# A change to a kernel

A Trainium2 kernel in raw Bass. Each change is traced through the code before it is run; then its result is given, and at the end why.

## The kernel

This version passes the check below. Parts that the changes do not touch are left out, as marked.

~~~python
import math
from contextlib import ExitStack
import concourse.bass as bass
from concourse import mybir
def vit_tower(nc, x, ln1_g, ln1_b, w_proj, b_proj, ln2_g, ln2_b, theta, w_comb, router,
              w_exp, out, slot_x, pair_y):
    f32 = mybir.dt.float32
    f16 = mybir.dt.float16
    bf16 = mybir.dt.bfloat16
    i32 = mybir.dt.int32
    u32 = mybir.dt.uint32
    ALU = mybir.AluOpType
    ACT = mybir.ActivationFunctionType
    AX = mybir.AxisListType.X
    TILES, P, KT, TOKX = x.shape
    TOK = TOKX - 1
    ONE_Q = TOK // 32 * 32
    D = w_proj.shape[1]
    D2 = D - P
    KD = KT * P
    SEQ = 9
    IMGS = TOK // SEQ
    NTOK = out.shape[0]
    LAST = NTOK - (TILES - 1) * TOK
    Q = theta.shape[0]
    HEADS = 12
    DK = Q // HEADS
    HB = 4
    HA = HEADS // HB
    DX = DK + 1
    E, _, EW = w_exp.shape
    HID = 768
    W2 = 2 * HID
    BLK = 256
    STEPS = HID // BLK
    HT = BLK // P
    CHUNK = P
    CHUNKS = (2 * NTOK + E * (CHUNK - 1)) // CHUNK
    ROW = D + (P - D2) + 1
    NP = 8
    PW = EW // NP
    STAGES = 6
    GROUPS = [(0, 3), (3, 5)]
    EPS = 1e-5
    BIG = 512.0
    MAGIC = 1.5 * 2.0 ** 23
    TWO_PI_A = 6.28125
    TWO_PI_B = 2 * math.pi - TWO_PI_A
    RSQRT_SEED = float(0x5F3759DF)
    EARLY = 4
    EARLY_VEC = 22
    def on_pool(n):
        return n >= EARLY_VEC and n % 3 != 2
    def splits(n):
        return sum(on_pool(i) == on_pool(n) for i in range(n + 1))
    def spread(ap, dim, n):
        shape = list(ap.shape)
        shape[dim] = n
        return ap.broadcast_to(shape)
    ctx = ExitStack()
    with ctx:
        def sb(name, shape, dt=f32):
            return ctx.enter_context(nc.sbuf_tensor(name, shape, dt))
        def sem(name):
            return ctx.enter_context(nc.semaphore(name))
        experts = sb("experts", [P, E * EW])
        flat = experts[:, :]
        hi_w = flat.bitcast(f16)
        lo_w = flat.bitcast(bf16)
        at = EARLY * EW
        gw = flat[:, at:at + KT * (D + 1)].rearrange("p (k d) -> p k d", k=KT)
        at += KT * (D + 1)
        xbuf = flat[:, at:at + 2 * KT * TOKX].rearrange("p (b k t) -> p b k t", b=2, k=KT)
        at += 2 * KT * TOKX
        GS = 4
        NG = KT // GS
        sq = flat[:, at:at + 2 * GS * TOK].rearrange("p (b k t) -> p b k t", b=2, k=GS)
        at += 2 * GS * TOK
        ssq = flat[:, at:at + 2 * GS * TOK].rearrange("p (b k t) -> p b k t", b=2, k=GS)
        at += 2 * GS * TOK
        def carve(size, dt=f32):
            nonlocal at
            at += size
            assert at <= E * EW
            return flat[:, at - size:at].bitcast(dt)
        diff = carve(P, i32)
        part = carve(TOK, i32)
# ... lines 88 to 90 left out
        spare_pair = carve(CHUNKS, i32)
        theta_b = carve(Q)
        e_iota_i = carve(E, i32)
        c_iota_i = carve(CHUNKS * E, i32).rearrange("p (c e) -> p c e", e=E)
        m_iota_i = carve(E * TILES, i32).rearrange("p (e t) -> p e t", e=E)
        wraw = flat[:, 2 * EW:2 * EW + KT * D].rearrange("p (k d) -> p k d", k=KT)
        stage = sb("stage", [P, STAGES, PW])
        gcol = sb("gcol", [P, KT])
        bcol = sb("bcol", [P, KT])
# ... lines 100 to 103 left out
        before = sb("before", [P, P], bf16)
# ... lines 105 to 133 left out
        QAB = TILES * 2 * HEADS * 4 * DK // 2
        PRB = HB * HA * TOK
        ANG = 3 * 3 * Q
        shared = sb("shared", [P, QAB + PRB + ANG])
        qab = shared[:, 0:QAB].bitcast(f16).rearrange("p (t s h r d) -> p t s h r d", t=TILES, s=2, h=HEADS, r=4)
        probs = shared[:, QAB:QAB + PRB].rearrange("p (b a t) -> p b a t", b=HB, a=HA)
        csum = h1[:, 0, :]
        c1_row = h1[ONE_Q:TOKX, 1, :]
        pick_one = yy[ONE_Q:TOKX, 0, 0, 0:TOK]
        ang = shared[:, QAB + PRB:QAB + PRB + ANG].rearrange("p (i t q) -> p i t q", i=3, t=3)
        TP = TOK + 1
        qabT = sb("qabT", [P, 2 * HA, TP], f16)
# ... lines 146 to 171 left out
        def reuse_shared(words, dt=f32):
            nonlocal at2
            at2 += words
            assert at2 <= QAB + PRB + ANG
            return shared[:, at2 - words:at2].bitcast(dt)
        xc = reuse_shared(4 * ROW).rearrange("p (j w) -> p j w", j=4)
        x1h = reuse_shared(2 * CHUNK, f16).rearrange("p (j k t) -> p j k t", j=2, k=2)
# ... lines 179 to 185 left out
        BANK = 512
        ps = ctx.enter_context(nc.psum_tensor("ps", [P, 8 * BANK], f32))
        def pcol(b, off, n, rows=P):
            return ps[0:rows, b * BANK + off:b * BANK + off + n]
        Y_BANKS = (3, 6)
        ps_qT = pcol(7, 0, BANK).bitcast(f16)
        def emb_at(t):
            return t * 256 if t < GROUPS[0][1] else 2 * BANK + (t - GROUPS[0][1]) * 256
        def ssq_at(t):
            return (7 * BANK + 400 if t < GROUPS[0][1] else 2 * BANK + 460) + t
        def proj_at(i):
            return i * 256
        w_in = [sem(f"w_in{j}") for j in range(4)]
        x0_in = [sem(f"x0_in{j}") for j in range(4)]
        x_in = [sem("x_in0"), sem("x_in1")]
        gain_in = sem("gain_in")
        bias_in = sem("bias_in")
        consts_in = sem("consts_in")
        stage_in = [sem(f"stage_in{j}") for j in range(STAGES)]
        hi_done = sem("hi_done")
        split_vec = sem("split_vec")
# ... lines 207 to 211 left out
        csum_ready = sem("csum_ready")
        c1_ready = sem("c1_ready")
        c_bcast = sem("c_bcast")
        sq_ready = sem("sq_ready")
        sq_used = sem("sq_used")
        ssq_ready = sem("ssq_ready")
        ssq_done = sem("ssq_done")
        tok_done = sem("tok_done")
        abs_ready = sem("abs_ready")
        cos_ready = sem("cos_ready")
        q_ready = sem("q_ready")
        qhl_ready = sem("qhl_ready")
# ... lines 224 to 261 left out
        vchain = sem("vchain")
        pchain = sem("pchain")
        N_CONSTS = 7 * 16
        KC = KT // 4
        def wait_x(eng, t, j):
            if t == 0:
                eng.wait_ge(x0_in[j], 16)
            else:
                eng.wait_ge(x_in[t % 2], 16 * ((t + 1) // 2))
        def take_rest(eng, ops, n):
            e, j = divmod(n, NP)
            to = 2 * e * EW + j * PW
            eng.wait_ge(hi_done, n + 1)
            ops.tensor_tensor(lo_w[:, to + EW:to + EW + PW], stage[:, n % STAGES, :], hi_w[:, to:to + PW],
                              ALU.subtract).then_inc(split_pool if on_pool(n) else split_vec, 1)
        block = ctx.enter_context(nc.Block())
        @block.sync
        def _(sp):
            def load_x(t):
                if t >= 2:
                    sp.wait_ge(tok_done, t - 1)
                    sp.wait_ge(sq_ready, NG * (t - 1))
                sp.dma_start(xbuf[:, t % 2], x[t]).then_inc(x_in[t % 2], 16)
            def load_piece(n):
                e, j = divmod(n, NP)
                k = n % STAGES
                if n >= STAGES:
                    sp.wait_ge(split_pool if on_pool(n - STAGES) else split_vec, splits(n - STAGES))
                sp.dma_start(stage[:, k, :], w_exp[e, :, j * PW:(j + 1) * PW]).then_inc(stage_in[k], 16)
            sp.dma_start(gcol[:, :], ln1_g).then_inc(gain_in, 16)
            wsrc = w_proj.rearrange("(p k) d -> p k d", p=P)
            for j in range(4):
                ks = slice(j * KC, (j + 1) * KC)
                sp.dma_start(wraw[:, ks, :], wsrc[:, ks, :]).then_inc(w_in[j], 16)
                sp.dma_start(xbuf[:, 0, ks, :], x[0, :, ks, :]).then_inc(x0_in[j], 16)
            sp.dma_start(bcol[:, :], ln1_b).then_inc(bias_in, 16)
            load_x(1)
            for dst, src in ((theta_b, theta), (ln2g_b, ln2_g), (ln2b_b, ln2_b), (bproj_b, b_proj)):
                sp.dma_start(dst[:, :], spread(src.rearrange("(o n) -> o n", o=1), 0, P)).then_inc(consts_in, 16)
            sp.dma_start(wcomb[:, :], w_comb).then_inc(consts_in, 16)
            sp.dma_start(rt1[:, :], router[0:P, :]).then_inc(consts_in, 16)
            sp.dma_start(rt2[:, :], router[P:D, :]).then_inc(consts_in, 16)
            for n in range(0, STAGES):
                load_piece(n)
            load_x(2)
            load_x(3)
            for n in range(STAGES, 14):
                load_piece(n)
            load_x(4)
            sp.wait_ge(pool_consts, 1)
            slots = slot_x.rearrange("(c p) w -> p c w", p=CHUNK)
            sp.dma_start(slots[:, :, 0:ROW - 1], spread(blank[:, :].rearrange("p (o w) -> p o w", o=1), 1, CHUNKS)).then_inc(blank_out, 16)
            sp.dma_start(slots[:, :, ROW - 1:ROW].bitcast(i32), spare_pair[:, :].rearrange("p (c o) -> p c o", o=1),
                         allow_slow_non_contiguous=True).then_inc(blank_out, 16)
            for n in range(14, NP * E):
                load_piece(n)
            sp.wait_ge(scattered, 16 * 2 * TILES)
            def load_chunk(c, j, reuse):
                if reuse:
                    sp.wait_ge(y_out[j % 2], 8 * (c - j) + (16 * (j // 2) - 16))
                sp.dma_start(xc[:, j, :], slot_x[bass.ts(c, CHUNK), :]).then_inc(xc_in[j], 16)
            for j in range(4):
                load_chunk(j, j, False)
            with sp.Fori(1, CHUNKS // 4) as i:
                for j in range(4):
                    load_chunk(4 * i + j, j, True)
            for k in range(2):
                sp.wait_ge(y_out[k], 16 * (CHUNKS // 2))
            for a, n, rows in ((0, TILES - 1, TOK), (TILES - 1, 1, LAST)):
                for k in range(2):
                    r0 = k * NTOK + a * TOK
                    sp.dma_start(got[0:rows, k, a:a + n, :],
                                 pair_y[r0:r0 + n * rows, :].rearrange("(t p) d -> p t d", p=rows)).then_inc(got_in, 16)
            sp.wait_ge(res_ready, TILES)
            for a, n, rows in ((0, TILES - 1, TOK), (TILES - 1, 1, LAST)):
                sp.dma_start(out[a * TOK:a * TOK + n * rows, :].rearrange("(t p) d -> p t d", p=rows),
                             h0[0:rows, a:a + n, :]).then_inc(out_done, 16)
            sp.wait_ge(out_done, 32)
        @block.gpsimd
        def _(pool):
            steps = [0]
            def link(ins):
                steps[0] += 1
                ins.then_inc(pchain, 1)
                pool.wait_ge(pchain, steps[0])
# ... lines 347 to 367 left out
            for t in range(TILES):
                acc = ssq[:, t % 2]
                for j in range(1, NG):
                    n = NG * t + j
                    pool.wait_ge(sq_ready, n + 1)
                    added = (NG - 1) * t + j
                    g.tensor_tensor(acc, acc, sq[:, added % 2], ALU.add).then_inc(sq_used, 1)
                    pool.wait_ge(sq_used, added)
                g.tensor_tensor(acc[:, 0:2], acc[:, 0:2], acc[:, 2:4], ALU.add).then_inc(ssq_ready, 1)
            for n in range(NP * E):
                if on_pool(n):
                    take_rest(pool, g, n)
# ... lines 380 to 394 left out
        def _(sc):
            a = nc.scalar
            def squares(t, j0, j1):
                for j in range(j0, j1):
                    n = NG * t + j
                    wait_x(sc, t, j * GS // KC)
                    if j == 0 and t >= 2:
                        sc.wait_ge(ssq_done, t - 1)
                    if j > 0 and (NG - 1) * t + j > 2:
                        sc.wait_ge(sq_used, (NG - 1) * t + j - 2)
                    dst = ssq[:, t % 2] if j == 0 else sq[:, ((NG - 1) * t + j) % 2]
                    a.activation(dst, xbuf[:, t % 2, j * GS:(j + 1) * GS, 0:TOK], ACT.Square).then_inc(sq_ready, 1)
            def high_part(n):
                e, j = divmod(n, NP)
                to = 2 * e * EW + j * PW
                if n == NP * 2:
                    sc.wait_ge(csum_ready, 1)
                if n == NP * EARLY:
                    sc.wait_ge(tok_done, TILES)
                    sc.wait_ge(ssq_done, TILES)
                    sc.wait_ge(blank_out, 32)
                sc.wait_ge(stage_in[n % STAGES], 16 * (n // STAGES + 1))
                a.copy(hi_w[:, to:to + PW], stage[:, n % STAGES, :]).then_inc(hi_done, 1)
            def cosine(n, dst, src):
                sc.wait_ge(abs_ready, n + 1)
                a.activation(dst, src, ACT.Sin, bias=halfpi[0:TOK, 0:1], scale=-1.0).then_inc(cos_ready, 1)
            def turned(t):
                sc.wait_ge(qT_done, t + 1)
                a.copy(qabT[:, :, 0:TOK], ps_qT[:, 0:2 * HA * TP].rearrange("p (g t) -> p g t", t=TP)[:, :, 0:TOK]).then_inc(qT_ready, 1)
            def attend(t):
                if t == 0:
                    turned(0)
                sc.wait_ge(scores_done, t + 1)
                if t >= 1:
                    sc.wait_ge(pv_done, t)
                a.activation(probs[0:TOK].rearrange("p b a t -> p b (a t)"),
                             ps[0:TOK, 3 * BANK:7 * BANK].rearrange("p (b n) -> p b n", b=HB)[:, :, 0:HA * TOK],
                             ACT.Exp, scale=DK ** -0.5).then_inc(probs_ready, 1)
                if t + 1 < TILES:
                    turned(t + 1)
            def outputs(g):
                t0, t1 = GROUPS[g]
                n = t1 - t0
                sc.wait_ge(oT_done, g + 1)
                a.copy(oT[:, 0:n, :], pcol(1, 0, n * TOK, Q).rearrange("p (t c) -> p t c", t=n)).then_inc(oT_ready, 1)
            def rows(g):
                t0, t1 = GROUPS[g]
                n = t1 - t0
                sc.wait_ge(xn_ready, g + 1)
                sc.wait_ge(xnT_done, g + 1)
                a.copy(xnT[:, 0, 0:n, :], pcol(5, 0, n * TOK).rearrange("p (t c) -> p t c", t=n))
                a.copy(xnT[0:D2, 1, 0:n, :], pcol(6, 0, n * TOK, D2).rearrange("p (t c) -> p t c", t=n)).then_inc(xnT_ready, 1)
                for k in range(2):
                    if k:
                        a.copy(xs[0:TOK, t0:t1, k, 0:D], xs[0:TOK, t0:t1, 0, 0:D])
                    last = a.copy(xs[0:TOK, t0:t1, k, D:ROW - 1], xs[0:TOK, t0:t1, 0, P:D])
                last.then_inc(xs_ready, 1)
            def high_parts(n0, n1):
                for n in range(n0, n1):
                    high_part(n)
            sc.wait_ge(pool_consts, 1)
            squares(0, 0, NG)
            cosine(0, ctheta[0:TOK, :], ang[0:TOK, 0, 0, :])
            squares(1, 0, NG // 2)
            high_parts(0, 3)
            squares(1, NG // 2, NG)
            high_parts(3, 6)
            squares(2, 0, NG // 2)
            sc.wait_ge(tok_done, 2)
            a.copy(c1_row, ps[ONE_Q:TOKX, emb_at(0):emb_at(0) + D]).then_inc(c1_ready, 1)
            high_parts(6, 10)
            squares(2, NG // 2, NG)
            high_parts(10, 12)
            squares(3, 0, NG)
            high_parts(12, 15)
            squares(4, 0, NG)
            cosine(1, ang[0:TOK, 1], ang[0:TOK, 0])
            high_parts(15, 22)
            attend(0)
            high_parts(22, 27)
            attend(1)
            cosine(2, ang[0:TOK, 1, 0:2], ang[0:TOK, 0, 0:2])
            high_parts(27, 32)
            attend(2)
            high_parts(32, 37)
            attend(3)
            outputs(0)
            high_parts(37, 41)
            attend(4)
            high_parts(41, 45)
            rows(0)
            outputs(1)
            high_parts(45, 49)
            rows(1)
            high_parts(49, 52)
            sc.wait_ge(gap_ready, 1)
            a.activation(gexp[:, :], gap[:, :], ACT.Exp).then_inc(gexp_ready, 1)
            high_parts(52, NP * E)
            def silu(n, s):
                sc.wait_ge(gu_done, n + 1)
                if not (isinstance(n, int) and n < 2):
                    sc.wait_ge(hid_ready, n - 1)
                a.activation(act[:, s % 2, :], pcol(s % 3, 0, BLK), ACT.Silu).then_inc(act_ready, 1)
            def hidden_high(n, s):
                sc.wait_ge(hidT_done, n + 1)
                a.copy(hh[:, s % 2], pcol(4 + s % 2, 0, BLK).rearrange("p (h t) -> p h t", h=HT)).then_inc(hh_ready, 1)
            def rows_high(c, j):
                sc.wait_ge(xcT_done, c + 1)
                a.copy(x1h[:, j % 2], pcol(7, 0, 2 * CHUNK).rearrange("p (k t) -> p k t", k=2)).then_inc(xh_ready, 1)
            def round4(first, last, c0, n0):
                for s in range(4 * STEPS):
                    j, r = divmod(s, STEPS)
                    silu(n0 + s, s)
                    if not (first and s == 0):
                        hidden_high(n0 + (s - 1), s - 1)
                    if r == 1 and not (last and j == 3):
                        rows_high(c0 + (j + 1), j + 1)
            rows_high(0, 0)
            round4(True, False, 0, 0)
            with sc.Fori(1, CHUNKS // 4 - 1) as i:
                round4(False, False, 4 * i, i * (4 * STEPS))
            round4(False, True, CHUNKS - 4, (CHUNKS - 4) * STEPS)
            hidden_high(CHUNKS * STEPS - 1, CHUNKS * STEPS - 1)
        @block.vector
        def _(dve):
            v = nc.vector
            steps = [0]
            def link(ins):
                steps[0] += 1
                ins.then_inc(vchain, 1)
                dve.wait_ge(vchain, steps[0])
            def rests(n0, n1):
                for n in range(n0, n1):
                    if not on_pool(n):
                        take_rest(dve, v, n)
            def rsqrt(var, t0, t1):
                vv, y, w = (rs[0:TOK, i, t0:t1] for i in (1, 0, 2))
                link(v.tensor_scalar(vv, var, 1.0, EPS, ALU.mult, ALU.add))
                link(v.tensor_scalar(rsi[0:TOK, t0:t1], vv.bitcast(i32), -0.5, RSQRT_SEED, ALU.mult, ALU.add))
                at = rsi[0:TOK, t0:t1].bitcast(f32)
                for _ in range(3):
                    link(v.scalar_tensor_tensor(w, at, -0.5, at, ALU.mult, ALU.mult))
                    link(v.tensor_tensor(w, w, vv, ALU.mult))
                    link(v.scalar_tensor_tensor(y, w, 1.5, at, ALU.add, ALU.mult))
                    at = y
            def normalize(dst, src, t0, t1):
                for t in range(t0, t1):
                    last = v.bn_stats(bns[0:TOK, t, :], src(t))
                link(last)
                for t in range(t0, t1):
                    last = v.bn_aggr(mv[0:TOK, t, :], bns[0:TOK, t, :])
                link(last)
                rsqrt(mv[0:TOK, t0:t1, 1], t0, t1)
                for t in range(t0, t1):
                    d = dst(t)
                    last = v.tensor_scalar(d, src(t)[:, 0:d.shape[1]], mv[0:TOK, t, 0:1], rs[0:TOK, 0, t:t + 1], ALU.subtract, ALU.mult)
                return last
            def reduce_angle(src, dst):
                link(v.tensor_scalar(dst(0), src, 1 / (2 * math.pi), MAGIC, ALU.mult, ALU.add))
                v.tensor_scalar(dst(1), dst(0), MAGIC, -TWO_PI_A, ALU.subtract, ALU.mult)
                link(v.tensor_scalar(dst(2), dst(0), MAGIC, -TWO_PI_B, ALU.subtract, ALU.mult))
                link(v.tensor_tensor(dst(0), dst(1), src, ALU.add))
                link(v.tensor_tensor(dst(1), dst(0), dst(2), ALU.add))
                v.scalar_tensor_tensor(dst(0), dst(1), -1.0, dst(1), ALU.mult, ALU.max).then_inc(abs_ready, 1)
            dve.wait_ge(gain_in, 16)
            v.memset(gw[:, :, D:D + 1], 1.0)
            for j in range(4):
                dve.wait_ge(w_in[j], 16)
                ks = slice(j * KC, (j + 1) * KC)
                v.tensor_tensor(gw[:, ks, 0:D], wraw[:, ks, :], spread(gcol[:, ks].rearrange("p (k o) -> p k o", o=1), 2, D),
                                ALU.mult).then_inc(gw_ready, 1)
            dve.wait_ge(pool_consts, 1)
            v.tensor_scalar(ident[:, :], diff[:, :], 0.0, None, ALU.is_equal)
            v.tensor_scalar(ident_h[:, :], diff[:, :], 0.0, None, ALU.is_equal)
            v.tensor_scalar(before[:, :], diff[:, :], 0.0, None, ALU.is_lt)
            img = imgd[:, :, :].rearrange("p i r -> p (i r)")
            v.tensor_scalar(mask_f[:, 0, :], img, 0.0, None, ALU.is_equal)
            link(v.tensor_scalar(mask_f[:, 1, :], img, 0.0, BIG, ALU.is_equal, ALU.mult))
            v.scalar_tensor_tensor(mask[:, 0, :], part[:, :], float(IMGS), mask_f[:, 0, :], ALU.is_equal, ALU.add)
            link(v.tensor_scalar(mask_f[:, 2, :], part[:, :], float(IMGS), -BIG, ALU.is_equal, ALU.mult))
            v.tensor_tensor(mask[:, 1, :], mask_f[:, 2, :], mask_f[:, 1, :], ALU.add)
            v.tensor_copy(e_iota[:, :], e_iota_i[:, :])
            v.tensor_copy(c_iota[:, :, :], c_iota_i[:, :, :])
            v.tensor_copy(m_iota[:, :, :], m_iota_i[:, :, :])
            v.tensor_scalar(pick_one, part[ONE_Q:TOKX, :], float(TOK - ONE_Q), None, ALU.is_equal)
            v.memset(either[:, TILES, :], 0.0)
            v.memset(topf[:, :, :], 0.0)
            v.memset(top[:, :, :], 0.0)
            v.tensor_scalar(valid[:, :], validi[:, :], float(NTOK), None, ALU.is_lt).then_inc(vec_consts, 1)
            dve.wait_ge(vec_consts, 1)
            dve.wait_ge(consts_in, N_CONSTS)
            reduce_angle(theta_b[0:TOK, :], lambda i: ang[0:TOK, i, 0, :])
            dve.wait_ge(bias_in, 16)
            link(v.tensor_tensor(wraw, wraw, spread(bcol[:, :].rearrange("p (k o) -> p k o", o=1), 2, D), ALU.mult))
            v.tensor_reduce(csum, wraw.rearrange("p k d -> p d k"), AX, ALU.add).then_inc(csum_ready, 1)
            rests(0, 12)
            dve.wait_ge(c_bcast, 1)
            v.tensor_copy(c1[0:TOK, :], pcol(6, 0, D, TOK))
            link(v.tensor_tensor(c2[:, :], pcol(6, D, D), bproj_b[:, :], ALU.add))
            def front(g):
                t0, t1 = GROUPS[g]
                n = t1 - t0
                dve.wait_ge(tok_done, t1)
                dve.wait_ge(ssq_done, t1)
                nm, msq, var = (small[0:TOK, i, t0:t1] for i in range(3))
                emb = ps[0:TOK, emb_at(t0):emb_at(t0) + n * 256].rearrange("p (t c) -> p t c", c=256)
                link(v.tensor_scalar(nm, emb[:, :, D], -1.0 / KD, None, ALU.mult))
                link(v.tensor_tensor(msq, nm, nm, ALU.mult))
                link(v.scalar_tensor_tensor(var, ps[0:TOK, ssq_at(t0):ssq_at(t0) + n], 1.0 / KD, msq, ALU.mult, ALU.subtract))
                rsqrt(var, t0, t1)
                for t in range(t0, t1):
                    last = v.scalar_tensor_tensor(y0[0:TOK, t, :], c1[0:TOK, :], small[0:TOK, 0, t:t + 1], emb[:, t - t0, 0:D], ALU.mult, ALU.add)
                link(last)
                for t in range(t0, t1):
                    last = v.scalar_tensor_tensor(y1[0:TOK, t, :], y0[0:TOK, t, :], rs[0:TOK, 0, t:t + 1], c2[0:TOK, :], ALU.mult, ALU.add)
                link(last)
                link(normalize(lambda t: y0[0:TOK, t, :], lambda t: y1[0:TOK, t, :], t0, t1))
                row = lambda w: spread(w[0:TOK, :].rearrange("p (o d) -> p o d", o=1), 1, n)
                link(v.tensor_tensor(y1[0:TOK, t0:t1, :], y0[0:TOK, t0:t1, :], row(ln2g_b), ALU.mult))
                link(v.tensor_tensor(h0[0:TOK, t0:t1, :], y1[0:TOK, t0:t1, :], row(ln2b_b), ALU.add))
                link(normalize(lambda t: y0[0:TOK, t, 0:Q], lambda t: h0[0:TOK, t, :], t0, t1))
                reduce_angle(y0[0:TOK, t0:t1, 0:Q], lambda i: ang[0:TOK, i, 0:n, :])
                dve.wait_ge(cos_ready, g + 2)
                qg = qx[0:TOK, t0:t1, :, 0:DK]
                v.tensor_tensor(qg, ang[0:TOK, 1, 0:n, :].rearrange("p t (h d) -> p t h d", d=DK),
                                spread(ctheta[0:TOK, :].rearrange("p (o h d) -> p o h d", o=1, d=DK), 1, n), ALU.mult).then_inc(q_ready, 1)
                dve.wait_ge(q_ready, g + 1)
                if g:
                    dve.wait_ge(qab_ready, t0)
                link(v.tensor_copy(qh[0:TOK, 0, 0:n, :].rearrange("p t (h d) -> p t h d", d=DK), qg))
                v.tensor_tensor(qh[0:TOK, 1, 0:n, :].rearrange("p t (h d) -> p t h d", d=DK), qg,
                                qh[0:TOK, 0, 0:n, :].rearrange("p t (h d) -> p t h d", d=DK), ALU.subtract).then_inc(qhl_ready, 1)
                dve.wait_ge(qhl_ready, g + 1)
                for t in range(n):
                    for side in range(2):
                        for part_n in range(2):
                            src = spread(qh[0:TOK, part_n, t, :].rearrange("p (h o d) -> p h o d", o=1, d=DK), 2, 2)
                            dst = qab[0:TOK, t0 + t, side]
                            dst = dst[:, :, part_n:4:2, :] if side == 0 else dst[:, :, 2 * part_n:2 * part_n + 2, :]
                            last = v.tensor_copy(dst, src)
                    last.then_inc(qab_ready, 1)
            def weighed(g):
                t0, t1 = GROUPS[g]
                n = t1 - t0
                dve.wait_ge(pv_done, t1)
                pv = pcol(2 * g, 0, n * HEADS * DX, TOK).rearrange("p (h d) -> p h d", d=DX)
                rd = rden[0:TOK, 0:n, :].rearrange("p t h -> p (t h)")
                link(v.reciprocal(rd, pv[:, :, DK]))
                v.tensor_tensor(o[0:TOK, 0:n, :].rearrange("p t (h d) -> p (t h) d", d=DK), pv[:, :, 0:DK],
                                spread(rd.rearrange("p (h o) -> p h o", o=1), 2, DK), ALU.mult).then_inc(o_ready, 1)
            def normed(g):
                t0, t1 = GROUPS[g]
                n = t1 - t0
                dve.wait_ge(proj_done, g + 1)
                link(v.tensor_tensor(h1[0:TOK, t0:t1, :], h0[0:TOK, t0:t1, :],
                                     ps[0:TOK, proj_at(0):proj_at(n)].rearrange("p (t c) -> p t c", c=256)[:, :, 0:D], ALU.add))
                normalize(lambda t: xs[0:TOK, t, 0, 0:D], lambda t: h1[0:TOK, t, :], t0, t1).then_inc(xn_ready, 1)
            def choose():
                dve.wait_ge(logits_done, 2)
                link(v.tensor_copy(logit[0:TOK, :, :], pcol(7, 0, TILES * E, TOK).rearrange("p (t e) -> p t e", e=E)))
                for t in range(TILES):
                    last = v.max(top[0:TOK, t, :], logit[0:TOK, t, :])
                link(last)
                for t in range(TILES):
                    last = v.max_index(topi[0:TOK, t, :], top[0:TOK, t, :], logit[0:TOK, t, :])
                link(last)
                link(v.tensor_copy(topf[0:TOK, :, :], topi[0:TOK, :, :]))
            front(0)
            rests(12, 22)
            front(1)
            rests(22, 32)
            weighed(0)
            rests(32, 37)
            normed(0)
            rests(37, 41)
            weighed(1)
            rests(41, 45)
            normed(1)
            rests(45, 49)
            choose()
            v.tensor_tensor(gap[:, :], top[:, :, 1], top[:, :, 0], ALU.subtract).then_inc(gap_ready, 1)
            eb = spread(e_iota[:, :].rearrange("p (o e) -> p o e", o=1), 1, TILES)
            vb = spread(valid[:, :].rearrange("p (t o) -> p t o", o=1), 2, E)
            v.tensor_tensor(hot[:, 0], eb, spread(topf[:, :, 0:1], 2, E), ALU.is_equal)
            link(v.tensor_tensor(hot[:, 1], eb, spread(topf[:, :, 1:2], 2, E), ALU.is_equal))
            link(v.tensor_tensor(posm[:, 0], hot[:, 0], hot[:, 1], ALU.add))
            v.tensor_tensor(either[:, 0:TILES, :], posm[:, 0], vb, ALU.mult).then_inc(either_ready, 1)
            dve.wait_ge(ranks_done, 1)
            te = TILES * E
            link(v.tensor_copy(place[:, :, :].rearrange("p t e -> p (t e)"), pcol(6, 0, te + E)))
            link(v.tensor_tensor(full[:, :, :], spread(place[:, TILES, :].rearrange("p (e o) -> p e o", o=1), 2, TILES), m_iota[:, :, :], ALU.is_gt))
            link(v.tensor_reduce(nch[:, 0, :], full[:, :, :], AX, ALU.add))
            link(v.tensor_tensor_scan(nch[:, 1, :], ones[:, 0:E], nch[:, 0, :], 0.0, ALU.mult, ALU.add))
            ends = nch[:, 1, :]
            link(v.tensor_tensor(base[:, :], ends, nch[:, 0, :], ALU.subtract))
            link(v.scalar_tensor_tensor(place[:, 0:TILES, :], spread(base[:, :].rearrange("p (o e) -> p o e", o=1), 1, TILES),
                                        float(CHUNK), place[:, 0:TILES, :], ALU.mult, ALU.add))
            for k in range(2):
                last = v.tensor_tensor(posm[:, k], hot[:, k], place[:, 0:TILES, :], ALU.mult)
            link(last)
            link(v.tensor_reduce(posf[:, :, :], posm[:, :, :, :], AX, ALU.add))
            v.tensor_copy(posi[:, :, :], posf[:, :, :]).then_inc(pos_ready, 1)
            link(v.tensor_tensor(cmp[:, :, :], c_iota[:, :, :], spread(ends.rearrange("p (o e) -> p o e", o=1), 1, CHUNKS), ALU.is_ge))
            link(v.tensor_reduce(cexp[:, :, :].rearrange("p a c -> p (a c)"), cmp[:, :, :], AX, ALU.add))
            link(v.scalar_tensor_tensor(cexp[:, :, :], cexp[:, :, :], float(E - 1), pow8[:, :, :], ALU.min, ALU.mult))
            link(v.tensor_reduce(words[:, :], cexp[:, :, :], AX, ALU.add))
            v.tensor_copy(wordsi[:, :], words[:, :]).then_inc(words_ready, 1)
            dve.wait_ge(gexp_ready, 1)
            link(v.tensor_scalar(wsel[:, 2, :], gexp[:, :], 1.0, None, ALU.add))
            link(v.reciprocal(wsel[:, 0, :], wsel[:, 2, :]))
            link(v.tensor_tensor(wsel[:, 1, :], wsel[:, 0, :], gexp[:, :], ALU.mult))
            rests(49, NP * E)
            def gate(n, s):
                dve.wait_ge(act_ready, n + 1)
                if not (isinstance(n, int) and n < 2):
                    dve.wait_ge(hidT_done, n - 1)
                v.tensor_tensor(hid[:, s % 2, :], act[:, s % 2, :], pcol(s % 3, BLK, BLK), ALU.mult).then_inc(hid_ready, 1)
            def hidden_low(n, s):
                dve.wait_ge(hh_ready, n + 1)
                v.tensor_tensor(hl[:, s % 2], pcol(4 + s % 2, 0, BLK).rearrange("p (h t) -> p h t", h=HT), hh[:, s % 2],
                                ALU.subtract).then_inc(hidT_ready, 1)
            def rows_low(c, j):
                dve.wait_ge(xh_ready, c + 1)
                v.tensor_tensor(x1l[:, j % 2, :], pcol(7, 0, CHUNK), x1h[:, j % 2, 0, :], ALU.subtract)
                v.tensor_tensor(x1h[D2:P, j % 2, 1, :], ps[D2:P, 7 * BANK + CHUNK:7 * BANK + 2 * CHUNK], x1h[D2:P, j % 2, 1, :],
                                ALU.subtract).then_inc(xcT_ready, 1)
            def finish(c, j, reuse):
                dve.wait_ge(down_done, c + 1)
                if reuse:
                    dve.wait_ge(y_out[j % 2], 8 * (c - j) + 16 * (j // 2))
                v.tensor_copy(yc[:, j % 2, :], pcol(Y_BANKS[j % 2], 0, D)).then_inc(y_ready, 1)
            def round4(first, last, c0, n0):
                for s in range(4 * STEPS):
                    j, r = divmod(s, STEPS)
                    gate(n0 + s, s)
                    if not (first and s == 0):
                        hidden_low(n0 + (s - 1), s - 1)
                    if r == 1 and not (last and j == 3):
                        rows_low(c0 + (j + 1), j + 1)
                    if r == 2 and not (first and j == 0):
                        if j == 0:
                            dve.wait_ge(down_done, c0)
                            dve.wait_ge(y_out[1], 8 * c0 - 16)
                            v.tensor_copy(yc[:, 1, :], pcol(Y_BANKS[1], 0, D)).then_inc(y_ready, 1)
                        else:
                            finish(c0 + (j - 1), j - 1, not (first and j - 1 < 2))
            rows_low(0, 0)
            round4(True, False, 0, 0)
# ... lines 743 to 756 left out
        def _(pe):
            mm = nc.tensor.matmul
            tr = nc.tensor.transpose
            def embed(t, k0, k1):
                m = TOKX if t == 0 else TOK
                dst = ps[0:m, emb_at(t):emb_at(t) + D + 1]
                for k in range(k0, k1):
                    if k % KC == 0 and (t == 0 or k == 0):
                        wait_x(pe, t, k // KC)
                        if t == 0:
                            pe.wait_ge(gw_ready, k // KC + 1)
                    last = mm(dst, xbuf[:, t % 2, k, 0:m], gw[:, k, :], start=k == 0, stop=k == KT - 1)
                if k1 == KT:
                    last.then_inc(tok_done, 1)
            def square_sum(t):
                pe.wait_ge(ssq_ready, t + 1)
                for i in range(2):
                    last = mm(ps[0:TOK, ssq_at(t):ssq_at(t) + 1], ssq[:, t % 2, i, :], ones[:, 0:1], start=i == 0, stop=i == 1)
                last.then_inc(ssq_done, 1)
            def turn_queries(t):
                pe.wait_ge(qab_ready, t + 1)
                if t >= 1:
                    pe.wait_ge(qT_ready, t)
                for side in range(2):
                    for a in range(HA):
                        j = side * HA + a
                        src = qab[0:TOK, t, side, a * HB:(a + 1) * HB].rearrange("p h r d -> p (h r d)")
                        last = tr(ps_qT[:, j * TP:j * TP + TOK], src, ident_h[0:TOK, 0:TOK])
                last.then_inc(qT_done, 1)
            def scores(t):
                pe.wait_ge(qT_ready, t + 1)
                for b in range(HB):
                    r = slice(32 * b, 32 * b + 32)
                    dst = ps[0:TOK, (3 + b) * BANK:(3 + b) * BANK + HA * TOK]
                    mm(dst, mask[r, 0, :], spread(mask[r, 1:2, :], 1, HA), start=True, stop=False)
                    for a in range(HA):
                        last = mm(dst[:, a * TOK:(a + 1) * TOK], qabT[r, a, 0:TOK], qabT[r, HA + a, 0:TOK], start=False, stop=a == HA - 1)
                last.then_inc(scores_done, 1)
            def weigh(t, i, g):
                pe.wait_ge(probs_ready, t + 1)
                for h in range(HEADS):
                    a, b = divmod(h, HB)
                    c = (2 * g) * BANK + (i * HEADS + h) * DX
                    last = mm(ps[0:TOK, c:c + DX], probs[0:TOK, b, a, :], qx[0:TOK, t, h, :], start=True, stop=True)
                last.then_inc(pv_done, 1)
            def project(g):
                t0, t1 = GROUPS[g]
                pe.wait_ge(o_ready, g + 1)
                for i in range(t1 - t0):
                    last = tr(pcol(1, i * TOK, TOK, Q), o[0:TOK, i, :], ident[0:TOK, 0:TOK])
                last.then_inc(oT_done, 1)
                pe.wait_ge(oT_ready, g + 1)
                for i in range(t1 - t0):
                    last = mm(ps[0:TOK, proj_at(i):proj_at(i) + D], oT[:, i, :], wcomb[:, :], start=True, stop=True)
                last.then_inc(proj_done, 1)
            def turn_normed(g):
                t0, t1 = GROUPS[g]
                pe.wait_ge(xn_ready, g + 1)
                for i in range(t1 - t0):
                    tr(pcol(5, i * TOK, TOK), xs[0:TOK, t0 + i, 0, 0:P], ident[0:TOK, 0:TOK])
                    last = tr(pcol(6, i * TOK, TOK, D2), xs[0:TOK, t0 + i, 0, P:D], ident[0:TOK, 0:TOK])
                last.then_inc(xnT_done, 1)
            def route(g):
                t0, t1 = GROUPS[g]
                pe.wait_ge(xnT_ready, g + 1)
                for i in range(t1 - t0):
                    mm(pcol(7, (t0 + i) * E, E, TOK), xnT[:, 0, i, :], rt1[:, :], start=True, stop=False)
                    last = mm(pcol(7, (t0 + i) * E, E, TOK), xnT[0:D2, 1, i, :], rt2[:, :], start=False, stop=True)
                last.then_inc(logits_done, 1)
# ... lines 826 to 831 left out
            mm(pcol(6, D, D), ones[:, :], csum, start=True, stop=True)
            pe.wait_ge(c1_ready, 1)
            mm(pcol(6, 0, D, TOK), pick_one, c1_row, start=True, stop=True).then_inc(c_bcast, 1)
            embed(3, 0, KC)
            square_sum(2)
# ... lines 837 to 840 left out
            pe.wait_ge(vec_consts, 1)
            pe.wait_ge(consts_in, N_CONSTS)
            turn_queries(0)
            for t in range(TILES):
# ... lines 845 to 865 left out
            TOP = 8 ** (CHUNKS // 2) - 1
            for k in range(2):
                pe.reg_mov(word[k], pe.value_load(wordsi[0:1, k:k + 1], min_val=0, max_val=TOP))
            def turn_rows(c, j):
                pe.wait_ge(xc_in[j % 4], 4 * (c - j % 4) + 16)
                if not (isinstance(c, int) and c == 0):
                    pe.wait_ge(xcT_ready, c)
                tr(pcol(7, 0, CHUNK), xc[:, j % 4, 0:P], ident[:, :])
                tr(pcol(7, CHUNK, CHUNK), xc[:, j % 4, P:P + CHUNK], ident[:, :]).then_inc(xcT_done, 1)
            def part_w(which, off, col, n):
                return (hi_w if which == 0 else lo_w)[:, bass.ds(off + (which * EW + col), n)]
            def gate_up(n, s, off):
                if not (isinstance(n, int) and n < 3):
                    pe.wait_ge(hid_ready, n - 2)
                j, r = divmod(s, STEPS)
                dst = pcol(s % 3, 0, 2 * BLK)
                k1, k2 = 2 * BLK * r, W2 + 2 * BLK * r
                mm(dst, x1h[:, j % 2, 0, :], part_w(0, off, k1, 2 * BLK), start=True, stop=False)
                mm(dst, x1h[:, j % 2, 0, :], part_w(1, off, k1, 2 * BLK), start=False, stop=False)
                mm(dst, x1l[:, j % 2, :], part_w(0, off, k1, 2 * BLK), start=False, stop=False)
                mm(dst, x1h[:, j % 2, 1, :], part_w(0, off, k2, 2 * BLK), start=False, stop=False)
                mm(dst, x1h[:, j % 2, 1, :], part_w(1, off, k2, 2 * BLK), start=False, stop=True).then_inc(gu_done, 1)
            def turn_hidden(n, s):
                pe.wait_ge(hid_ready, n + 1)
                if not (isinstance(n, int) and n < 2):
                    pe.wait_ge(hidT_ready, n - 1)
                for h in range(HT):
                    last = tr(pcol(4 + s % 2, h * P, P), hid[:, s % 2, h * P:(h + 1) * P], ident[:, :])
                last.then_inc(hidT_done, 1)
            def down(c, n, s, off):
                y = pcol(Y_BANKS[s // STEPS % 2], 0, D)
                pe.wait_ge(hidT_ready, n + 1)
                r = s % STEPS
                if r == 0 and not (isinstance(c, int) and c < 2):
                    pe.wait_ge(y_ready, c - 1)
                for h in range(HT):
# ... lines 902 to 909 left out
            def offset(k):
                return pe.snap(offs[k], min_val=0, max_val=(E - 1) * 2 * EW)
            def round4(first, last, c0, n0):
                for s in range(4 * STEPS):
# ... lines 914 to 920 left out
                    gate_up(n0 + s, s, off)
                    if not (first and s < 1):
                        turn_hidden(n0 + (s - 1), s - 1)
                    if r == 1 and not (last and j == 3):
                        turn_rows(c0 + (j + 1), j + 1)
                    if not (first and s < 2):
                        jd = (s - 2) // STEPS
                        down(c0 + jd, n0 + (s - 2), s - 2, offset(jd % 2))
# ... lines 929 to 932 left out
            turn_rows(0, 0)
            for split, total in ((split_pool, sum(map(on_pool, range(NP * E)))), (split_vec, sum(not on_pool(n) for n in range(NP * E)))):
                pe.wait_ge(split, total)
            round4(True, False, 0, 0)
# ... lines 937 to 939 left out
            S = CHUNKS * STEPS
# ... lines 941 to 943 left out
def kernel(x, L0_tok_ln1_g, L0_tok_ln1_b, L0_tok_W_proj, L0_tok_b_proj, L0_tok_ln2_g, L0_tok_ln2_b,
# ... lines 945 to 948 left out
    P, PATCH, SEQ, IMGS, TILES, BLK = 128, 32, 9, 13, 5, 256
    x = np.asarray(x)
    B, C, H, W = x.shape
    tok = x.reshape(B, C, H // PATCH, PATCH, W // PATCH, PATCH).transpose(0, 2, 4, 3, 5, 1).reshape(B * SEQ, -1)
    K = tok.shape[1]
    KT = K // P
    TOK = IMGS * SEQ
# ... lines 956 to 960 left out
    E, HID, D = Wg.shape
# ... lines 962 to 975 left out
    args = [nc.dram_tensor(k, a.shape, mybir.dt.from_np(a.dtype), kind="ExternalInput").ap() for k, a in ins.items()]
    n_tok = B * SEQ
    chunks = (2 * n_tok + E * (P - 1)) // P
    args.append(nc.dram_tensor("out", (n_tok, D), mybir.dt.float32, kind="ExternalOutput").ap())
    args.append(nc.dram_tensor("slot_x", (chunks * P, 2 * P + 1), mybir.dt.float32, kind="Internal").ap())
    args.append(nc.dram_tensor("pair_y", (2 * n_tok + chunks * P, D), mybir.dt.float32, kind="Internal").ap())
    vit_tower(nc, *args)
    r = run_bass_kernel_spmd(nc, [ins], core_ids=[0])
    return r.results[0]["out"].reshape(B, SEQ, D)
~~~

## The check

Each version is built for the chip and then run in the instruction-level simulator with its race detector on. The run must end, and the outputs must be finite and agree with the reference within bounds. A version can fail by a data race, a semaphore race, a deadlock, NaN or inf, wrong values, a read of memory that it has not written, or a refusal by the build. The simulator fills memory that was never written with NaN and refuses most reads of bytes that still belong to an earlier tile.

## Change 1, to the kernel above

~~~diff
--- before.py
+++ after.py
@@ -48,9 +48,9 @@
     TWO_PI_B = 2 * math.pi - TWO_PI_A
     RSQRT_SEED = float(0x5F3759DF)
     EARLY = 4
-    EARLY_VEC = 22
+    EARLY_VEC = 12
     def on_pool(n):
-        return n >= EARLY_VEC and n % 3 != 2
+        return n >= EARLY_VEC
     def splits(n):
         return sum(on_pool(i) == on_pool(n) for i in range(n + 1))
     def spread(ap, dim, n):
@@ -304,8 +304,10 @@
             for n in range(0, STAGES):
                 load_piece(n)
             load_x(2)
+            for n in range(STAGES, 9):
+                load_piece(n)
             load_x(3)
-            for n in range(STAGES, 14):
+            for n in range(9, 14):
                 load_piece(n)
             load_x(4)
             sp.wait_ge(pool_consts, 1)
@@ -454,42 +456,43 @@
                     high_part(n)
             sc.wait_ge(pool_consts, 1)
             squares(0, 0, NG)
+            squares(1, 0, NG // 2)
+            for j in range(4):
+                squares(1, 4 + j, 5 + j)
+                high_part(j)
+            for j in range(NG):
+                squares(2, j, j + 1)
+                if j == 4:
+                    sc.wait_ge(tok_done, 2)
+                    a.copy(c1_row, ps[ONE_Q:TOKX, emb_at(0):emb_at(0) + D]).then_inc(c1_ready, 1)
+                high_part(4 + j)
             cosine(0, ctheta[0:TOK, :], ang[0:TOK, 0, 0, :])
-            squares(1, 0, NG // 2)
-            high_parts(0, 3)
-            squares(1, NG // 2, NG)
-            high_parts(3, 6)
-            squares(2, 0, NG // 2)
-            sc.wait_ge(tok_done, 2)
-            a.copy(c1_row, ps[ONE_Q:TOKX, emb_at(0):emb_at(0) + D]).then_inc(c1_ready, 1)
-            high_parts(6, 10)
-            squares(2, NG // 2, NG)
-            high_parts(10, 12)
-            squares(3, 0, NG)
-            high_parts(12, 15)
+            for j in range(NG):
+                squares(3, j, j + 1)
+                if j < 6:
+                    high_part(12 + j)
             squares(4, 0, NG)
             cosine(1, ang[0:TOK, 1], ang[0:TOK, 0])
-            high_parts(15, 22)
+            high_parts(18, 22)
             attend(0)
-            high_parts(22, 27)
+            high_parts(22, 28)
             attend(1)
             cosine(2, ang[0:TOK, 1, 0:2], ang[0:TOK, 0, 0:2])
-            high_parts(27, 32)
+            high_parts(28, 34)
             attend(2)
-            high_parts(32, 37)
+            high_parts(34, 40)
             attend(3)
             outputs(0)
-            high_parts(37, 41)
+            high_parts(40, 46)
             attend(4)
-            high_parts(41, 45)
+            high_parts(46, 50)
             rows(0)
             outputs(1)
-            high_parts(45, 49)
+            high_parts(50, 54)
             rows(1)
-            high_parts(49, 52)
+            high_parts(54, NP * E)
             sc.wait_ge(gap_ready, 1)
             a.activation(gexp[:, :], gap[:, :], ACT.Exp).then_inc(gexp_ready, 1)
-            high_parts(52, NP * E)
             def silu(n, s):
                 sc.wait_ge(gu_done, n + 1)
                 if not (isinstance(n, int) and n < 2):
@@ -582,12 +585,12 @@
             v.memset(top[:, :, :], 0.0)
             v.tensor_scalar(valid[:, :], validi[:, :], float(NTOK), None, ALU.is_lt).then_inc(vec_consts, 1)
             dve.wait_ge(vec_consts, 1)
-            dve.wait_ge(consts_in, N_CONSTS)
-            reduce_angle(theta_b[0:TOK, :], lambda i: ang[0:TOK, i, 0, :])
             dve.wait_ge(bias_in, 16)
             link(v.tensor_tensor(wraw, wraw, spread(bcol[:, :].rearrange("p (k o) -> p k o", o=1), 2, D), ALU.mult))
             v.tensor_reduce(csum, wraw.rearrange("p k d -> p d k"), AX, ALU.add).then_inc(csum_ready, 1)
-            rests(0, 12)
+            dve.wait_ge(consts_in, N_CONSTS)
+            reduce_angle(theta_b[0:TOK, :], lambda i: ang[0:TOK, i, 0, :])
+            rests(0, EARLY_VEC)
             dve.wait_ge(c_bcast, 1)
             v.tensor_copy(c1[0:TOK, :], pcol(6, 0, D, TOK))
             link(v.tensor_tensor(c2[:, :], pcol(6, D, D), bproj_b[:, :], ALU.add))
@@ -660,17 +663,11 @@
                 link(last)
                 link(v.tensor_copy(topf[0:TOK, :, :], topi[0:TOK, :, :]))
             front(0)
-            rests(12, 22)
             front(1)
-            rests(22, 32)
             weighed(0)
-            rests(32, 37)
             normed(0)
-            rests(37, 41)
             weighed(1)
-            rests(41, 45)
             normed(1)
-            rests(45, 49)
             choose()
             v.tensor_tensor(gap[:, :], top[:, :, 1], top[:, :, 0], ALU.subtract).then_inc(gap_ready, 1)
             eb = spread(e_iota[:, :].rearrange("p (o e) -> p o e", o=1), 1, TILES)
@@ -703,7 +700,6 @@
             link(v.tensor_scalar(wsel[:, 2, :], gexp[:, :], 1.0, None, ALU.add))
             link(v.reciprocal(wsel[:, 0, :], wsel[:, 2, :]))
             link(v.tensor_tensor(wsel[:, 1, :], wsel[:, 0, :], gexp[:, :], ALU.mult))
-            rests(49, NP * E)
             def gate(n, s):
                 dve.wait_ge(act_ready, n + 1)
                 if not (isinstance(n, int) and n < 2):
~~~

### Trace

**Step 1. The hunks in order.**
- `EARLY_VEC` 22→12 and `on_pool`: pieces 0–11 go to Vector (`split_vec`), 12 and up to Pool (`split_pool`); `splits` follows.
- SP: pieces 6–8 move ahead of `load_x(3)`; 9–13 follow it (`stage`, `stage_in`, `x_in`).
- ACT: squares are interleaved with high parts. `cosine(0)` moves from after `squares(0, 0, NG)` to after the tile-2 loop, and so after the `c1_row` copy. Later high-part ranges shift. All remaining ones precede the `gap_ready` wait.
- DVE: csum now precedes the theta `reduce_angle` (`ang`, `theta_b`, `abs_ready`), then `rests(0, EARLY_VEC)`.
- DVE: the `rests` calls between fronts, attention and choose are removed.
- DVE: the final `rests(49, NP * E)` is removed.

**Step 2. Do the literal indices fit NG?** `squares(1, 0, NG // 2)` followed by j = 4..7, and `high_part(4 + j)` over NG followed by `high_part(12 + j)`, need NG = 8, hence KT = 32 and KC = 8. The input shape is not printed. In `kernel`, KT = 8C with PATCH 32. The wait `j * GS // KC` covers a block of four only if KC = 2C is a multiple of 4. C = 3 would let block j = 1 (k 4..7) wait for only the first six columns. C = 4 fits: KT = 32, NG = 8. The tile-1 blocks are then 0–3 and 4–7, each once. High parts run 0–3, 4–11, 12–17, 18–21, 22–27, 28–33, 34–39, 40–45, 46–49, 50–53, 54–63, each once if E = 8, the value that `TOP = 8 ** ...` suggests. The trace continues with these values.

**Step 3. Can the stage ring stall?** Piece n waits for the split of n − 6. Pieces 6, 7, 8 need `split_vec` 1, 2, 3; piece 17 needs `split_vec` 12; piece 18 needs `split_pool` = `splits(12)` = 1; piece 63 needs `splits(57)` = 46. Vector reaches `rests(0, 12)` after `bias_in` and `consts_in`, both issued earlier on SP. ACT takes high parts 12–17 during tile 3, using pieces whose predecessors are Vector's. Pool reaches piece 12 only after all additions, so after `squares(4, 0, NG)`; ACT runs those before high part 18. No cycle appears there.

**Step 4. x loads.** `load_x(2)` needs `tok_done` 1 and `sq_ready` 8. `load_x(3)` needs 2 and 16; ACT reaches 16 with `squares(1, 7, 8)`, ahead of high part 3. `load_x(4)` needs 3 and 24, and 24 comes with `squares(2, 7, 8)`. Piece 14 comes after `load_x(4)`; high part 14 follows `squares(3, 2, 3)`. All satisfiable.

**Step 5. sq buffers.** For t = 1, j = 4, ACT waits `sq_used` ≥ 7 + 4 − 2 = 9 and writes `sq[:, 11 % 2]`; Pool addition 9 was that slot's previous reader. At t = 2, j = 4 the wait is 16 and the slot is 18 % 2 = 0, last read by addition 16. Closed by the `sq_used` wait.

**Step 6. c1 earlier relative to high parts.** Before the copy, ACT now needs pieces 6 and 7, hence `split_vec` 2. Vector's first two splits do not need `c_bcast`, which it awaits only after `rests`. The copy reads bank 0 after `tok_done` 2, when tiles 0 and 1 there are complete. Closed by `sc.wait_ge(tok_done, 2)`.

**Step 7. theta_b against expert 4 and up.** Formerly `csum_ready` also followed the theta reads; now it precedes them. Can the parts of expert 4 and up overwrite `theta_b` too soon? ACT passes `cosine(0)`, with `sc.wait_ge(abs_ready, n + 1)`, well before piece 32. The `abs_ready` increment follows both linked reads of `src`. Closed.

**Step 8. wraw against expert 2.** High part 16 waits `csum_ready`; Pool's low part follows `hi_done`. Closed.

**Step 9. Who protects `ang` while `cosine(0)` reads it?** The read is `cosine(0, ctheta[0:TOK, :], ang[0:TOK, 0, 0, :])`. The next writer is Vector in `front(0)`: `reduce_angle(..., lambda i: ang[0:TOK, i, 0:n, :])`, with n = 3. Its first op writes `dst(0)` = `ang[0:TOK, 0, 0:3, :]`, which contains the slice being read. Vector's `cos_ready` wait, `dve.wait_ge(cos_ready, g + 2)`, stands after that `reduce_angle`, so it cannot protect the write.

Before the change, `cosine(0)` preceded the `c1_row` copy on ACT. The chain `c1_ready` → PE → `c_bcast` → Vector's `dve.wait_ge(c_bcast, 1)` therefore ordered the read before `front(0)`. That chain now starts at j = 4 of tile 2, ahead of `cosine(0)`.

**Step 10. Does another wait replace it?** Vector's waits before the new write, with the latest ACT instruction each implies:
- `rests(0, 12)`: `hi_done` ≥ 12, high part 11, the instruction just before `cosine(0)`.
- `c_bcast`: the c1 copy, earlier still.
- `tok_done` ≥ 3: embeds 0–2. `load_x(2)` needs only `sq_ready` 8.
- `ssq_done` ≥ 3: `square_sum(2)`, after `ssq_ready` 3, after Pool's `sq_ready` ≥ 24, that is `squares(2, 7, 8)`. The `embed(3, 0, KC)` in front of it needs `load_x(3)`, whose `sq_ready` bound is 16.

None reaches beyond high part 11. The first ACT increment after `cosine(0)`, other than its own `cos_ready`, is `sq_ready` 25 in `squares(3, 0, 1)`, and none of these chains requires it. Lines 826–831 and 837–840 of PE are left out; the former may hold waits, though the printed chain shows none on `cos_ready`.

The engines run independently and synchronise only through semaphores, as the Trainium skill says in its architecture overview. The many Vector operations of `front(0)` before its angle reduction make an overlap improbable in time, yet they order nothing.

**Step 11. Remaining places.** `cosine(1)` and `cosine(2)` still precede Vector's `cos_ready` 2 and 3 waits; `front(1)` overwrites `ang` after the first of these. The final PE waits on `split_pool` and `split_vec` compute their totals from `on_pool`: 52 and 12. `gap_ready` now comes after all high parts, and Pool's splits do not depend on `gexp`. Pool's lines after the split loop are left out.

**Step 12. Weighing.** The ring, loads and counts appear to close. The one fault is the read of `ang` on ACT against Vector's rewrite in `front(0)`: the move of `cosine(0)` behind the c1 copy dropped the only order between them. A race detector working from semaphore order should report it whatever the timing. The forecast is a data race, with a small allowance for an ordering wait among the PE lines left out.

Verdict before the run: it fails with a data race (chance of passing: 9 in 100).

### Result

The version failed with a data race.

~~~text
RaceCondition: Single-core race (core 0)
WRITE(shared) without proper synchronization with prior op READ(shared) which is Activation instruction #38, but this WRITE is only synchronized with Activation instructions through #37.
Prior Instruction I-727 : ACT Activation wait:S[abs_ready]>=1 out=[dt.float32@ctheta_set:[[96, 117], [1, 96]]] in=[dt.float32@shared_set+3324:[[4188, 117], [1, 96]], dt.float32@halfpi_set:[[1, 117], [1, 1]], -1, 0] func=ActivationFunctionType.Sin  update:S[cos_ready]++1
Current Instruction I-1364 : DVE TensorScalarPtr wait:S[vchain]>=54 out=[dt.float32@shared_set+3324:[[4188, 117], [1, 288]]] in=[dt.float32@yy_set:[[1920, 117], [192, 3], [1, 96]], 0.15915494309189535, 12582912] op0=AluOpType.mult reverse0=False op1=AluOpType.add reverse1=False apply_transpose=False is_tensor_scalar_addr=False is_scalar_tensor_tensor=False is_tensor_tensor_scan=False negate_second_output=False  update:S[vchain]++1
~~~

## Trying a fix

Step 9 found this fault. Activation #38, I-727, is `cosine(0)` reading `shared_set+3324`. I-1364 is `front(0)`'s first angle operation, writing 288 columns there while ordered only through #37. The repair must put a count of `cos_ready` before that write.

~~~diff
--- before.py
+++ after.py
@@ -617,4 +617,5 @@
                 link(v.tensor_tensor(h0[0:TOK, t0:t1, :], y1[0:TOK, t0:t1, :], row(ln2b_b), ALU.add))
                 link(normalize(lambda t: y0[0:TOK, t, 0:Q], lambda t: h0[0:TOK, t, :], t0, t1))
+                dve.wait_ge(cos_ready, g + 1)
                 reduce_angle(y0[0:TOK, t0:t1, 0:Q], lambda i: ang[0:TOK, i, 0:n, :])
                 dve.wait_ge(cos_ready, g + 2)
~~~

For `front(0)` the new wait counts `cosine(0)`, so its read ends before `ang` is rewritten. For `front(1)` it asks for 2, which Vector has already seen. No cycle arises: ACT reaches `cosine(0)` after high part 11, whose needs Vector meets in `rests(0, EARLY_VEC)`. The moved order of pieces and cosines stays. The remaining risk is a second fault in the left-out Pool or Vector lines, perhaps one that leaned on the removed `rests`. Chance of passing: 85 in 100.

The patched version passed the check.

The pass confirms the cause and the one-line cure; the patched version was not run on a chip. `dve.wait_ge(cos_ready, g + 1)` rules out the overlap of `cosine(0)` with the angle reduction of `front(0)`, which was the race itself, and the rest of the change stays. At g = 1 it adds no order, since `front(0)` already waited for 2. Moving `cosine(0)` before `high_part(11)` would also order the read, through `hi_done`, so the statement before the patch that the repair must put a count of `cos_ready` before the write is too strict.

## Why change 1 failed

Engines are ordered only by semaphores: the Trainium skill's architecture overview says so, and the message applies it. Before the change, `cosine(0)` came before high part 0 and the `c1_row` copy, so both the `hi_done` waits in `rests(0, 12)` and the `c_bcast` wait covered the read. A chip lacks the order too, so a late `cosine(0)` could read overwritten angles; how likely that is was not run.

The trace in hindsight. Steps 9 and 10 decided it: the `cos_ready` wait follows the write, and `hi_done` ≥ 12 reaches no further than high part 11.

Step 12 is false where it says the move "dropped the only order between them". Before the change, high parts 0–11 also followed `cosine(0)`, so the `hi_done` waits ordered the read as well as `c_bcast`.

The doubt in step 10 about the left-out PE lines 826–831 and 837–840 is settled by the message: no wait there covers the read. Step 2 assumed NG = 8 from an unprinted shape. The message's count agrees with it: 8 + 4 + 8 + 16 + 1 = 37 ACT instructions stand before `cosine(0)`. The patched version's pass also bears out step 11's view of the printed waits on the later cosines.

To carry over. When a read is moved later on one engine, list every wait that the next writer performs before its write, and find the last instruction on the reading engine that each wait proves. A wait on the read's own semaphore that stands after the write does not protect it.
